# A change to a kernel

A Trainium2 kernel in Tile. Each change is traced through the code before it is run; then its result is given, and at the end why.

## The inputs

From the reference program:

~~~python
kernel_name = 'mk_seq_postln_d4_jaxref_r4_6b13e6'
~~~

The reference program's inputs, by name, type and shape:

~~~text
L0_attn_x: float32 [2, 1024, 1024]
L0_attn_Wqk_w: float32 [256, 1024]
L0_attn_Wqk_b: float32 [256]
L0_attn_Wv_w: float32 [128, 1024]
L0_attn_Wv_b: float32 [128]
L0_attn_Wo_w: float32 [1024, 128]
L0_attn_Wo_b: float32 [1024]
L0_ffn_up: float32 [16, 64, 256]
L0_ffn_down: float32 [16, 256, 64]
L0_ffn_perm: int32 [1024]
L1_attn_conv_w: float32 [3, 1024, 768]
L1_attn_conv_b: float32 [768]
L1_attn_wq: float32 [256, 16, 64]
L1_attn_bq: float32 [16, 64]
L1_attn_wk: float32 [256, 16, 64]
L1_attn_bk: float32 [16, 64]
L1_attn_wv: float32 [256, 16, 64]
L1_attn_bv: float32 [16, 64]
L1_attn_wo: float32 [16, 64, 256]
L1_attn_bo: float32 [256]
L1_attn_proj_w: float32 [256, 1024]
L1_attn_proj_b: float32 [1024]
L1_ffn_weight: float32 [1024, 1024]
L1_ffn_bias: float32 [1024]
L1_ffn_gate_w: float32 [8, 1024]
L1_ffn_in_channel_scale: float32 [8, 1024]
L1_ffn_out_channel_scale: float32 [8, 1024]
L2_attn_in_proj_w: float32 [1024, 4096]
L2_attn_conv_w: float32 [2048, 4]
L2_attn_conv_b: float32 [2048]
L2_attn_x_proj_w: float32 [96, 2048]
L2_attn_dt_proj_w: float32 [2048, 64]
L2_attn_dt_bias: float32 [2048]
L2_attn_A_log: float32 [2048, 16]
L2_attn_D_param: float32 [2048]
L2_attn_out_proj_w: float32 [1024, 2048]
L2_attn_dt_ln_w: float32 [64]
L2_attn_B_ln_w: float32 [16]
L2_attn_C_ln_w: float32 [16]
L2_ffn_w_packed: int32 [1024, 512]
L2_ffn_w_scales: float32 [1024, 8]
L2_ffn_perm: int32 [1024]
L2_ffn_bias: float32 [1024]
L3_attn_Wqkv: float32 [1024, 768]
L3_attn_bqkv: float32 [768]
L3_attn_Wo: float32 [256, 1024]
L3_attn_bo: float32 [1024]
L3_ffn_base_W: float32 [1024, 1024]
L3_ffn_base_b: float32 [1024]
L3_ffn_router_W: float32 [15, 1024]
L3_ffn_router_b: float32 [15]
L3_ffn_A: float32 [8, 16, 1024]
L3_ffn_B: float32 [8, 1024, 16]
L3_ffn_expert_map: int32 [15]
~~~

## The kernel

This version passes the check below. Parts that the changes do not touch are left out, as marked.

~~~python
import math
from contextlib import ExitStack
import concourse.bass as bass
import concourse.tile as tile
from concourse import mybir
from concourse.masks import make_identity
F = mybir.dt.float32
I = mybir.dt.int32
R = mybir.dt.float32r
AF = mybir.ActivationFunctionType
ALU = mybir.AluOpType
AX = mybir.AxisListType
PSUM = bass.MemoryType.PSUM
DRAM = bass.MemoryType.DRAM
P = 128
B = 2
S = 1024
D = 1024
NT = S // P
KD = D // P
HALF = 512
WB = 8
class Net:
    def __init__(self, ctx, tc, ins, out):
# ... lines 25 to 28 left out
        self.bp = ctx.enter_context(tc.tile_pool(name="bp", bufs=2))
# ... lines 30 to 35 left out
        self.x = c.tile([P, NT, D], F, name="x")
# ... lines 37 to 48 left out
    def nm(self, s):
        self.count += 1
        return f"{s}_{self.count}"
    def ps(self):
        return self.pp.tile([P, HALF], F, tag="ps", name=self.nm("ps"))
# ... lines 54 to 65 left out
    def row(self, name):
        t = self.bp.tile([P, D], F, tag="row", name=self.nm("row"))
        self.nc.sync.dma_start(t, self.i[name].partition_broadcast(P))
        return t
    def evac(self, out, in_):
# ... lines 71 to 73 left out
        else:
            self.nc.scalar.copy(out, in_)
# ... lines 76 to 103 left out
    def add_row(self, row, tt):
        self.nc.gpsimd.tensor_tensor(self.x[:, tt, :], self.x[:, tt, :], row, ALU.add)
# ... lines 106 to 162 left out
    def l0(self, b):
# ... lines 164 to 166 left out
        row = self.row("l0_bo")
        up = [self.w(i["l0_up"][j]) for j in range(2)]
        down = [self.w(i["l0_down"][j]) for j in range(2)]
        xd, yd = [[self.dp.tile([D, HALF], F, name=self.nm(n)) for _ in range(2)] for n in ("xd", "yd")]
        with self.tc.tile_pool(name=self.nm("l0a"), bufs=1) as lp, self.tc.tile_pool(name=self.nm("l0b"), bufs=2) as tp:
# ... lines 172 to 184 left out
            for tt in range(4):
                self.add_row(row, tt)
# ... lines 187 to 192 left out
            def qkv(s, th, scalar):
# ... lines 194 to 217 left out
                for a in range(2):
                    nc.scalar.copy(v[2 * th + a][:, :, :, 0:16], pv[:, 2 * a : 2 * a + 2])
# ... lines 220 to 284 left out
                    on = tp.tile([P, 16, 16], F, tag="on", name=self.nm("on"))
# ... lines 286 to 398 left out
            with self.tc.manual_schedule():
# ... lines 400 to 414 left out
                for tt in range(4, NT):
                    self.add_row(row, tt)
# ... lines 417 to 435 left out
    def l1_attn(self, b, yd, op):
        nc, i = self.nc, self.i
        row = self.row("l1_projb")
        with self.tc.tile_pool(name=self.nm("l1a"), bufs=1) as lp, self.tc.tile_pool(name=self.nm("l1s"), bufs=2) as spool:
# ... lines 440 to 453 left out
            bv = self.row("l1_bv")
            gate = self.param(op, "l1_gate", [P, KD, 32])
            qkv = lp.tile([P, 6, S], F, name=self.nm("qkv"))
            vh = lp.tile([P, 4, D], F, name=self.nm("vh"))
# ... lines 458 to 462 left out
            if b == 0:
                self.cvd = self.dp.tile([6, 2, P, D], F, name=self.nm("cvd"))
# ... lines 465 to 592 left out
            def attend(calls, per):
# ... lines 594 to 648 left out
                def outputs(n):
# ... lines 650 to 662 left out
                    nc.scalar.copy(qh[:, 4 * g : 4 * g + 4, tt * P : (tt + 1) * P], po.rearrange("p (a t) -> p a t", a=4))
# ... lines 664 to 726 left out
            with self.tc.manual_schedule():
# ... lines 728 to 732 left out
                for co in range(6):
# ... lines 734 to 738 left out
                    for tt in range(4 * co, min(4 * co + 4, NT)):
                        calls.append(lambda tt=tt: self.add_row(row, tt))
# ... lines 741 to 751 left out
    def l1_ffn(self, b, project, early):
        nc, i = self.nc, self.i
        row = self.row("l1_fb")
        with self.tc.tile_pool(name=self.nm("l1f"), bufs=1) as lp, self.tc.tile_pool(name=self.nm("l1t"), bufs=2) as tp:
            gate, ics, ocs = early
            ws = lp.tile([P, KD, D], R, name=self.nm("ws"))
            part = self.param(lp, "l1_part", [32, 4])
            rT = lp.tile([32, S], R, name=self.nm("rT"))
            ic, oc = [lp.tile([32, D], R, name=self.nm(n)) for n in ("ic", "oc")]
            parts, os = {}, {}
            def stack(out, in_, c):
                n = in_.shape[-1]
                hi = tp.tile([32, D], R, tag="ph", bufs=1, name=self.nm("ph"))[:, :n]
                t = tp.tile([32, D], F, tag="pt", bufs=1, name=self.nm("pt"))[:, :n]
                nc.scalar.copy(hi, in_)
# ... lines 767 to 771 left out
            def route(th):
                w = {}
                def logits():
                    w["l"] = tp.tile([P, HALF], F, tag="lT", bufs=1, name=self.nm("lT"))
                    nc.scalar.copy(w["l"], self.thin(gate, th))
# ... lines 777 to 802 left out
            def scale_in(tt):
                hi, lo = parts[tt] = [tp.tile([P, KD, P], R, tag=t, name=self.nm(t)) for t in ("hi", "lo")]
                for g in range(2):
                    ks = slice(4 * g, 4 * g + 4)
                    xs = self.xT[:, ks, 1 + tt * P : 1 + (tt + 1) * P]
                    nc.scalar.copy(hi[:, ks, :], xs)
                    nc.vector.tensor_tensor(lo[:, ks, :], xs, hi[:, ks, :].bitcast(F), ALU.subtract)
            def scale_out(tt):
                for nh in range(2):
# ... lines 812 to 816 left out
                    nc.scalar.copy(os[tt, nh], p)
# ... lines 818 to 827 left out
            with self.tc.manual_schedule():
# ... lines 829 to 851 left out
                self.add_row(row, 0)
                for n in range(NT):
                    if n + 1 < NT:
                        self.add_row(row, n + 1)
# ... lines 856 to 888 left out
    def l2_attn(self, b, ready, last):
# ... lines 890 to 893 left out
        with (
            self.tc.tile_pool(name=self.nm("l2a"), bufs=1) as lp,
            self.tc.tile_pool(name=self.nm("l2q"), bufs=3) as qp,
            self.tc.tile_pool(name=self.nm("l2t"), bufs=2) as tp,
        ):
# ... lines 899 to 913 left out
            for j in range(2):
                nc.scalar.copy(rep[:, 8 * j : 8 * j + 8, :].rearrange("p g n -> p (g n)"), self.w(i["l2_rep"][j]))
# ... lines 916 to 918 left out
            def tmp(tag, bufs=2, n=HALF):
                return tp.tile([P, n], F, tag=tag, bufs=bufs, name=self.nm(tag))
            def dram(tag, shape, dtype=F):
                return [[self.dp.tile(shape, dtype, name=self.nm(tag)) for _ in range(NCH)] for _ in range(2)]
            xcd, szd, yd = [dram(t, [P, HALF]) for t in ("xcd", "szd", "yd")]
            dxd = dram("dxd", [32, 4, HALF])
            ZB = 3
            px, norms, hl, hs, dA, py, xs = {}, {}, {}, {}, {}, {}, {}
            diag = {}
            late = {}
            def at(k, f, *args):
                late.setdefault(k, []).append((f, args))
            def l2_x(u, c, p):
                xp = tmp("xp", 1, HALF + 3)
                nc.scalar.copy(xp[:, 0:3], hist[:, c, :])
                nc.scalar.copy(xp[:, 3:], p)
                nc.scalar.copy(hist[:, c, :], xp[:, HALF:])
                nc.scalar.activation(p, xp[:, 0:HALF], AF.Identity, scale=cw[:, c, 0:1], bias=cb[:, c : c + 1])
                return xp
            def l2_taps(c, p, xp):
                for k in range(1, 4):
                    nc.vector.scalar_tensor_tensor(p, xp[:, k : k + HALF], cw[:, c, k : k + 1], p, ALU.mult, ALU.add)
            def l2_silu(u, c, p):
                acc = tmp("xo")
                self.other = True
                nc.scalar.activation(acc, p, AF.Silu)
                nc.sync.dma_start(xcd[u][c][:], acc)
                return acc
            def l2_px(u, c, acc):
                if c == 0:
                    px[u] = self.ps()
                nc.tensor.matmul(
                    px[u][:NF, :], wx[:, c * NF : (c + 1) * NF], acc, start=c == 0, stop=c == NCH - 1
                )
            quarter = []
            def l2_in(u, c):
                u0 = u * HALF
                p = self.ps()
                w = ready.pop(0) if ready else self.w(i["l2_in"][c])
                self.mm(p, [(w[:, k * P : (k + 1) * P], self.xcols(k, u0, HALF)) for k in range(KD)])
                if c:
                    l2_px(u, c - 1, xo.pop())
                elif u == 0:
                    last()
                xp = l2_x(u, c, p)
                l2_taps(c, p, xp)
                xo.append(l2_silu(u, c, p))
                if b == 0 and u == 0:
                    if c % 4 == 0:
                        quarter.append(self.l2_dequant(c // 4))
                    elif c % 4 < 3:
                        quarter[-1](c % 4 - 1)
            def l2_norm(u):
                raw = tmp("xo")
                nc.scalar.copy(raw[:NF, :], px.pop(u)[:NF, :])
                p = self.ps()
                for tt in range(4):
                    nc.tensor.transpose(
                        p[:, tt * NF : (tt + 1) * NF], raw[:NF, tt * P : (tt + 1) * P], self.ident[:NF, :NF]
                    )
                pn = tmp("pn", 1, 4 * NF)
                nc.scalar.activation(pn, p[:, : 4 * NF], AF.Square)
                ss = self.small([P, 4, 3], "ss")
                parts = ((0, NR), (NR, N), (NR + N, N))
                pnv, pv = [t.rearrange("p (t f) -> p t f", f=NF) for t in (pn, p[:, : 4 * NF])]
                for j, (lo, n) in enumerate(parts):
                    nc.vector.tensor_reduce(ss[:, :, j], pnv[:, :, lo : lo + n], AX.X, ALU.add)
                nc.vector.tensor_scalar(ss[:, :, 0:1], ss[:, :, 0:1], 1.0 / NR, 1e-6, ALU.mult, ALU.add)
                nc.vector.tensor_scalar(ss[:, :, 1:3], ss[:, :, 1:3], 1.0 / N, 1e-6, ALU.mult, ALU.add)
                rr = self.small([P, 4, 3], "rr")
                self.rsqrt(rr, ss)
                for tt in range(4):
                    for j, (lo, n) in enumerate(parts):
                        nc.vector.scalar_tensor_tensor(
                            pnv[:, tt, lo : lo + n], pv[:, tt, lo : lo + n], rr[:, tt, j : j + 1],
                            lnw[:, lo : lo + n], ALU.mult, ALU.mult,
                        )
                return pnv
            def l2_spread(u, pnv):
                pT = self.ps()
                for tt in range(4):
                    nc.tensor.transpose(pT[:NF, tt * P : (tt + 1) * P], pnv[:, tt, :], self.ident)
                dbc = tp.tile([NF + 1, HALF], F, tag="dbc", bufs=2, name=self.nm("dbc"))
                nc.scalar.copy(dbc[:NF, :], pT[:NF, :])
# ... lines 1003 to 1015 stand in the diff
                    p, wd[c // 8][: NF + 1, (c % 8) * P : (c % 8 + 1) * P], norms[u][0], start=True, stop=True
                )
                xs[u, c] = xc = tmp("xi")
                at(k + 3, nc.sync.dma_start, xc, xcd[u][c][:])
                e, one, lg = tmp("e", 1), tmp("one", 1), tmp("lg", 1)
                dt, dtx = lg, e
                rl = tmp("rl", 1)
                def act1():
                    nc.scalar.activation(rl, p, AF.Relu)
                    nc.scalar.activation(e, p, AF.Abs)
                    nc.scalar.activation(e, e, AF.Exp, scale=-1.0)
                def act2():
                    nc.scalar.activation(one, e, AF.Identity, bias=self.one)
                    nc.scalar.activation(lg, one, AF.Ln)
                    nc.scalar.activation(one, one, AF.Identity, bias=neg)
                def pool1():
                    nc.gpsimd.tensor_tensor(e, e, one, ALU.subtract)
                    nc.gpsimd.tensor_tensor(lg, lg, e, ALU.add)
                def sum1():
                    nc.gpsimd.tensor_tensor(dt, lg, rl, ALU.add)
                def times_x():
                    nc.gpsimd.tensor_tensor(dtx, dt, xc, ALU.mult)
                    for j in range(4):
                        nc.sync.dma_start(dxd[u][c][:, j, :], dtx[32 * j : 32 * j + 32, :])
                def parts():
                    hi, lo = hl[u, c] = [tp.tile([P, HALF], R, tag=t, bufs=2, name=self.nm(t)) for t in ("hi", "lo")]
                    nc.scalar.copy(hi, dt)
                    nc.gpsimd.tensor_tensor(lo, dt, hi.bitcast(F), ALU.subtract)
                for n, f in ((1, act1), (2, act2), (3, pool1), (4, sum1), (5, times_x), (7, parts)):
                    at(k + n, f)
            def of(k):
                return k // SL, k % SL // 8, k % 8 // 2, k % 2
            def rows(k):
                u, c, q, jj = of(k)
                h = qp.tile([P, 2, HALF], F, tag="h", bufs=9, name=self.nm("h"))
                src = dxd[u][c][8 * q : 8 * q + 8, 2 * jj : 2 * jj + 2, :].rearrange("d j t -> d (j t)")
                nc.sync.dma_start(
                    h.rearrange("p j t -> p (j t)"), src.unsqueeze(0).to_broadcast([N, 8, 2 * HALF])
                )
                hs[k] = h
            def times_b(k):
                nc.gpsimd.tensor_tensor(
                    hs[k], hs[k], norms[of(k)[0]][1].unsqueeze(1).to_broadcast([P, 2, HALF]), ALU.mult
                )
            def decay(k, m):
                u, c, q, jj = of(k)
                dA[k, m] = self.ps()
                for n in range(2):
                    nc.tensor.matmul(dA[k, m], rep[:, 8 * jj + 4 * m + q, :], hl[u, c][n], start=n == 0, stop=n == 1)
                g = 16 * c + 4 * q + 2 * jj + m
                nc.scalar.activation(dA[k, m], dA[k, m], AF.Exp, scale=A[:, g : g + 1])
            def scan(k, m):
                u, c, q, jj = of(k)
                g = 16 * c + 4 * q + 2 * jj + m
                nc.vector.tensor_tensor_scan(
                    hs[k][:, m, :], dA.pop((k, m)), hs[k][:, m, :], hst[:, g : g + 1] if u else 0.0, ALU.mult, ALU.add
                )
            def keep(k):
                u, c, q, jj = of(k)
                if u == 0:
                    g = 16 * c + 4 * q + 2 * jj
                    nc.scalar.copy(hst[:, g : g + 2], hs[k][:, :, HALF - 1])
            def times_c(k):
                nc.vector.tensor_tensor(
                    hs[k], hs[k], norms[of(k)[0]][3].unsqueeze(1).to_broadcast([P, 2, HALF]), ALU.mult
                )
            def states(k):
                u, c, q, _ = of(k)
                if q == 0:
                    py[u, c] = self.ps()
                    nc.tensor.matmul(py[u, c], diag.pop((u, c)), xs.pop((u, c)), start=True, stop=False)
                for j in range(4):
                    nc.tensor.matmul(
                        py[u, c][32 * j : 32 * j + 32, :], self.sel[:, q, :], hs[k - 1 + j // 2][:, j % 2, :],
                        start=False, stop=q == 3,
                    )
            def skip(u, c):
                diag[u, c] = tmp("dg", 1, P)
                nc.scalar.activation(diag[u, c], self.ident, AF.Identity, scale=dpar[:, c : c + 1])
            def y_in(k):
                u, c = k // SL, k % SL // 8
                sz = tmp("zs", 1)
# ... lines 1098 to 1114 left out
                            p, w["w"][:, k * P : (k + 1) * P], self.xcols(k, u0, HALF), start=k == 0, stop=k == KD - 1
                        )
                        if k == KD - 1:
                            def x():
                                w["x"] = l2_x(u, c, p)
                            at(now + 1, x)
                            at(now + 2, lambda: l2_taps(c, p, w["x"]))
                            def s():
                                w["s"] = l2_silu(u, c, p)
                                self.table()
                            at(now + 3, s)
                    return load, [(call, k) for k in range(KD)]
                return [one(u, c) for c in range(NCH)]
            def xproj(u):
                def one(c2):
                    w = {}
                    def load():
                        w["x"] = self.w()
                        for n in range(2):
                            nc.sync.dma_start(w["x"][:, n * HALF : (n + 1) * HALF], xcd[u][2 * c2 + n][:])
                    def call(n, now):
                        l2_px(u, 2 * c2 + n, w["x"][:, n * HALF : (n + 1) * HALF])
                        if 2 * c2 + n == NCH - 1:
                            at(now + 1, lambda: at(now + 3, l2_spread, u, l2_norm(u)))
                    return load, [(call, n) for n in range(2)]
                return [one(c2) for c2 in range(NCH // 2)]
            def gates(u):
                zs = []
                def one(c):
                    w = {}
                    def load():
                        w["w"] = self.w(i["l2_in"][16 + c])
                    def call(k, now):
                        if k == 0:
                            w["p"] = self.ps()
                        p = w["p"]
                        nc.tensor.matmul(
                            p, w["w"][:, k * P : (k + 1) * P], self.xcols(k, u * HALF, HALF), start=k == 0, stop=k == KD - 1
                        )
                        if k == KD - 1:
                            def z():
                                zs.append((c, tmp("zo", ZB)))
                                nc.scalar.copy(zs[-1][1], p)
                            at(now + 1, z)
                            if c % 2:
                                def silu():
                                    self.other = True
                                    for cc, zo in zs:
                                        nc.scalar.activation(zo, zo, AF.Silu)
                                        nc.sync.dma_start(szd[u][cc][:], zo)
                                    zs.clear()
                                    self.table()
                                at(now + 2, silu)
                    return load, [(call, k) for k in range(KD)]
                return [one(c) for c in range(NCH)]
            def outs(u):
                w = {}
                def load(nh, pr, c2):
                    wt = self.w(i["l2_out"][nh, c2])
                    y = self.w()[:, :HALF].rearrange("p (c t) -> p c t", c=2)
                    for cc in range(2):
                        nc.sync.dma_start(y[:, cc, :], yd[u][2 * c2 + cc][:, pr * 2 * P : (pr + 1) * 2 * P])
                    w["w", nh, pr, c2] = wt, y
                def call(nh, pr, c2, cc, t, now):
                    if c2 == 0 and cc == 0:
                        w[nh, pr, t] = self.ps()
                    p = w[nh, pr, t]
                    wt, y = w["w", nh, pr, c2]
                    last = c2 == NCH // 2 - 1 and cc == 1
                    nc.tensor.matmul(
                        p, y[:, cc, t * P : (t + 1) * P], wt[:, cc * HALF : (cc + 1) * HALF],
                        start=c2 == 0 and cc == 0, stop=last,
                    )
                    if last:
                        at(now + 1, self.add_x, 4 * u + 2 * pr + t, nh, p)
                gap = [(None,)] * 6
                return [
                    (
                        lambda v=(nh, pr, c2): load(*v),
                        gap * (c2 == 0) + [(call, nh, pr, c2, cc, t) for cc in range(2) for t in range(2)],
# ... lines 1195 to 1200 stand in the diff
            l2_px(0, NCH - 1, xo.pop())
            BEFORE = 23
            with self.tc.manual_schedule():
                todo, ahead = [], []
                def take(units, lead):
                    for n, (load, calls) in enumerate(units):
                        ahead.append((len(todo) - lead, load))
                        todo.extend(calls)
                take(gates(0), 20)
                take(ins(1), 20)
                z1 = gates(1)
                take(z1[:2], 20)
                take(xproj(1), 4)
                take(z1[2:], 20)
                taken = 0
                at(-BEFORE, lambda: at(4 - BEFORE, l2_spread, 0, l2_norm(0)))
                for k in range(-BEFORE, 2 * SL + 6):
                    if -16 <= k < 2 * SL - 16 and k % 8 == 0:
                        l2_dt((k + 16) // SL, (k + 16) % SL // 8, k)
                    if k == SL + 12:
                        take(outs(0), 8)
                    if k == -1 or k == SL:
                        l2_cr(max(k, 0) // SL)
                    n = 3 if k < -1 else 2 + (k % 8 == 0) if k < SL else 2 - (k % 4 == 3)
                    batch = []
                    for _ in range(n):
                        while ahead and ahead[0][0] <= taken:
                            ahead.pop(0)[1]()
                        if taken < len(todo):
                            batch.append(todo[taken])
                            taken += 1
                    def pe(last=False):
                        while batch and (last or len(batch) > n - 1):
                            f, *args = batch.pop(0)
                            if f:
                                f(*args, k)
                    live = 0 <= k < 2 * SL
                    if 0 <= k + 6 < 2 * SL:
                        rows(k + 6)
                    if 0 <= k + 2 < 2 * SL:
                        times_b(k + 2)
                    if 0 <= k - 1 < 2 * SL:
                        keep(k - 1)
                    pe()
                    for m in range(2):
                        if live:
                            scan(k, m)
                        if 0 <= k + 1 < 2 * SL:
                            decay(k + 1, m)
                        if m:
                            break
                        if k % 2 == 1 and 0 <= k - 2 < 2 * SL:
                            states(k - 2)
                        for f, args in late.pop(k, []):
                            f(*args)
                        pe(True)
                    if 0 <= k - 1 < 2 * SL:
                        times_c(k - 1)
                    if live and k % 8 == 4:
                        v = y_in(k)
                        at(k + 6, lambda k=k, v=v: y_out(k, v))
                    if live and k % 8 == 0:
                        skip(k // SL, k % SL // 8)
                while late:
                    for f, args in late.pop(min(late)):
                        f(*args)
        return yd[1]
    def l2_dequant(self, c):
        nc, i = self.nc, self.i
        if c == 0:
            self.wq = self.dp.tile([D, D], F, name=self.nm("wq"))
        idx = self.small([P, 2], "idx", I)
        nc.sync.dma_start(idx, i["l2_perm"][:, c, :])
        sc = self.w()
        for g in range(2):
            nc.sync.dma_start(sc[64 * g : 64 * g + 64, :], i["l2_scales"][2 * c + g].partition_broadcast(64))
        pk = self.w().bitcast(I)
        nc.sync.dma_start(pk, i["l2_packed"][c * P : (c + 1) * P, :])
        def rows(s):
            f = self.w()
# ... lines 1281 to 1293 left out
    def late(self, b, yd):
        nc, i = self.nc, self.i
        NCH, NR = 16, 15
        rows = {"l2_fb": self.row("l2_fb"), "l3_bo": self.row("l3_bo")}
        with self.tc.tile_pool(name=self.nm("l3a"), bufs=1) as lp, self.tc.tile_pool(name=self.nm("l3p"), bufs=2) as tp:
# ... lines 1299 to 1314 left out
            before = lp.tile([P, NR, NR], F, name=self.nm("before"))
# ... lines 1316 to 1322 left out
            wb = self.param(lp, "l3_B", [P, D])
# ... lines 1324 to 1326 left out
            def turn_x(tt, row):
                self.to_xT(tt)
                nc.gpsimd.tensor_tensor(self.x[:, tt, :], self.x[:, tt, :], row, ALU.add)
# ... lines 1330 to 1435 left out
            def route(th):
                lT = tp.tile([P, HALF], F, tag="lT", bufs=1, name=self.nm("lT"))
                nc.scalar.copy(lT, self.thin(rw, th))
# ... lines 1439 to 1489 left out
            with self.tc.manual_schedule():
# ... lines 1491 to 1515 left out
                row = self.row("l3_fb")
                wo = [self.w(i["l3_wo"][k]) for k in range(2)]
                wa = lp.tile([P, D], F, name=self.nm("wa"))
# ... lines 1519 to 1521 left out
                for n in range(1, NT + 1):
# ... lines 1523 to 1532 left out
                    if n >= 7:
                        turn_x(n - 7, row)
                self.ln_scale(2)
                join(wo, 3)
                turn_x(2, row)
                self.ln_scale(3)
                mix(1)
                turn_x(3, row)
# ... lines 1541 to 1547 left out
                for n in range(NT):
# ... lines 1549 to 1556 left out
                    for tt in late:
                        turn_x(tt, row)
# ... lines 1559 to 1570 left out
def net_kernel(tc, ins, out):
    with ExitStack() as ctx:
# ... lines 1573 to 1575 left out
        for b in range(B):
            for tt in range(4):
                net.to_xT(tt)
            with tc.tile_pool(name=net.nm("l1o"), bufs=1) as op:
                w = net.l1_ffn(b, *net.l1_attn(b, net.l0(b), op))
            net.late(b, net.l2_attn(b, *w))
def layouts(g):
# ... lines 1583 to 1587 left out
    def wide(w):
        return rows(np.concatenate([w, np.zeros((32 - w.shape[0], D), np.float32)]).T, 8)[0].reshape(P, KD, 32)
# ... lines 1590 to 1592 left out
    w = g("L0_attn_Wqk_w").reshape(P, 2, D)
# ... lines 1594 to 1650 left out
    o["l3_A"] = rows(g("L3_ffn_A").reshape(P, D).T, 8)[0]
# ... lines 1652 to 1654 left out
def kernel(**inputs):
# ... lines 1656 to 1664 left out
    out = nc.dram_tensor("out", (B, S, D), F, kind="ExternalOutput").ap()
# ... lines 1666 to 1669 left out
~~~

## The check

Each version is built for the chip and then run in the instruction-level simulator with its race detector on. The run must end, and the outputs must be finite and agree with the reference within bounds. A version can fail by a data race, a semaphore race, a deadlock, NaN or inf, wrong values, a read of memory that it has not written, or a refusal by the build. The simulator fills memory that was never written with NaN and refuses most reads of bytes that still belong to an earlier tile. Tile gives a tile its slot at its first write; tiles of one tag take their slots in the order in which the code first writes them, while other ready work may be reordered; a deadlock over slots is found when the kernel is built.

## Change 1, to the kernel above

~~~diff
--- before.py
+++ after.py
@@ -1003,13 +1003,12 @@
                 nc.gpsimd.memset(dbc[NF : NF + 1, :], 1.0)
                 bcd = self.dp.tile([2 * N, HALF], F, name=self.nm("bcd"))
                 nc.sync.dma_start(bcd[:], dbc[NR:NF, :])
-                br, cr = tmp("br"), tmp("cr", 1)
+                br, cr = tmp("br"), crs[:, u * HALF : (u + 1) * HALF]
                 for t, r0 in ((br, 0), (cr, N)):
                     nc.sync.dma_start(t, bcd[r0 : r0 + N, :].unsqueeze(1).to_broadcast([N, 8, HALF]))
                 norms[u] = [dbc, br, cr, None]
             def l2_cr(u):
-                norms[u][3] = self.ps()
-                nc.scalar.copy(norms[u][3], norms[u][2])
+                norms[u][3] = norms[u][2]
             def l2_dt(u, c, k):
                 p = self.ps()
                 nc.tensor.matmul(
@@ -1195,6 +1194,7 @@
                     )
                     for pr in range(2) for nh in range(2) for c2 in range(NCH // 2)
                 ]
+            crs = self.bp.tile([P, D], F, tag="row", name=self.nm("row"))
             xo = []
             for c in range(NCH):
                 l2_in(0, c)
~~~

### Trace

1. The hunks in order.
- `l2_spread`: `cr` changes from `tmp("cr", 1)`, a [128, 512] fp32 tile in `tp`, to `crs[:, u * HALF : (u + 1) * HALF]`, columns 0:512 for u=0 and 512:1024 for u=1.
- `l2_cr`: the PSUM tile from `self.ps()` and the ScalarE copy go; `norms[u][3]` becomes the same access as `norms[u][2]`.
- Before `xo = []`: `crs` is a [P, D] fp32 tile from `bp`, tag "row", which has 2 slots.

2. Is `crs` bound when `l2_spread` reads it? It is a closure variable, assigned before the `l2_in(0, c)` loop. The first `l2_spread` comes from `at(-BEFORE, lambda: at(4 - BEFORE, l2_spread, 0, l2_norm(0)))`, so at k = -19 in the schedule loop. The name is bound well before that.

3. Do the "row" slots rotate without a cycle? The printed first writes for b=0 run `l0_bo`, `l1_projb`, `l1_bv`, `l1_fb`, `crs`, `l2_fb`, `l3_bo`, `l3_fb`. With two slots, `crs` needs `l1_bv` (or an older one) finished while `l1_fb` may remain live. `l1_bv` belongs to `l1_attn`, whose instructions all precede `l2_attn`. If `last()`, whose body is left out, still reads `l1_fb`, that occupies only the other slot.
After it, `l2_fb` takes the `l1_fb` slot, and `l3_bo` waits for the last read of `crs`, the `times_c` of k-1 = 2*SL-1. That is inside `l2_attn`, ahead of `late` in the code. Nothing in `l2_attn` depends on `l3_bo`, so the wait points backwards only. For b=1 `l0_bo` and its successors follow `l3_fb`, the same pattern.

4. Space: "row" slots are already [128, 1024] fp32, so `bp` keeps its size; `tp` loses one 2048-byte slot, and one PSUM tile per u is no longer requested. No growth.

5. Is the DMA destination legal? `nc.sync.dma_start(t, bcd[r0 : r0 + N, :].unsqueeze(1).to_broadcast([N, 8, HALF]))` moves 16*8*512 = 65536 elements; the slice has 128*512 = 65536. The source is three-dimensional against a two-dimensional destination, as with `br`. What is new is a row pitch of 1024 elements against a run of 512. Splitting 128 partitions into 16 by 8 gives partition 8n+d regardless of that pitch, and each run of 512 stays in its row: columns 0:512 or 512:1024. No column leaves the tile.

6. Who writes the bytes `times_c` reads? For u=0: `bcd` is written from `dbc[NR:NF, :]`, then the DMA at k=-19 fills columns 0:512 on all 128 partitions. At k=-1 `l2_cr(0)` only aliases; the first `times_c(0)` is at loop k=1. For u=1: `xproj(1)` reaches `l2_spread(1)`, which sets `norms[1]`; at k=SL `l2_cr(1)` aliases columns 512:1024; the first u=1 `times_c` is at k=SL+1. The removed copy used to carry the wait on the DMA; now VectorE reads the DMA's tile directly, and Tile derives that read-after-write from the tile access.

7. Does the u=1 write damage u=0 reads? While u=0 `times_c` reads columns 0:512 up to loop k=SL, the second DMA writes 512:1024. The bytes are disjoint: 0..2047 and 2048..4095 per partition. If dependencies were taken tile-wide, the DMA would merely wait for earlier reads; no later instruction is needed by them.

8. Is the new operand legal for VectorE? `nc.vector.tensor_tensor(hs[k], hs[k], norms[...][3].unsqueeze(1).to_broadcast([P, 2, HALF]), ALU.mult)` now has two SBUF fp32 inputs, both starting at partition 0, hence the same quadrant; the Trainium skill's VectorE page names differing start quadrants as the hazard, which is absent. GpSimd's `times_b` reads SBUF too; the SBUF page makes that an exclusive port lock, which costs time and does not change data.

9. Values: the removed ScalarE copy was fp32 to fp32, so C reaches the multiply unchanged. Removing one long-lived "ps" tile only shortens PSUM occupancy; `decay`, `states` and `outs` keep their own tiles and order. The neighbouring ScalarE instructions took nothing else from the copy.

10. Weighing: no fault follows from the printed lines. The riskiest new access is the DMA into half of `crs` in a shared "row" slot; disjoint column halves and the backward-only slot order close it. Residual doubt is the unequal-rank DMA into a strided slice and the left-out lines. The forecast is that the check passes.

Verdict before the run: it passes the check (chance of passing: 88 in 100).

### Result

The version passed the check. It also gave the right result on a Trainium2 chip.

## Why change 1 passed

A near version deadlocked:

~~~text
DeadlockException: Deadlock detected!
Tile cr_2134_9075 (needed by I-9077, InstDMACopy from kernel.py::1008) is waiting for a slot of tag 'cr' of pool 'l2t_1257' (bufs=1); all of that tag's slots are held by cr_1505_6013.
If the tiles on a line above must be live at the same time, raise bufs= for their tag or give some of them another tag.
  line 1665, in kernel: with tile.TileContext(nc) as tc:
~~~

From that version to this one:

~~~diff
--- before.py
+++ after.py
@@ -1004,5 +1004,5 @@
                 bcd = self.dp.tile([2 * N, HALF], F, name=self.nm("bcd"))
                 nc.sync.dma_start(bcd[:], dbc[NR:NF, :])
-                br, cr = tmp("br"), tmp("cr", 1)
+                br, cr = tmp("br"), crs[:, u * HALF : (u + 1) * HALF]
                 for t, r0 in ((br, 0), (cr, N)):
                     nc.sync.dma_start(t, bcd[r0 : r0 + N, :].unsqueeze(1).to_broadcast([N, 8, HALF]))
@@ -1195,4 +1195,5 @@
                     for pr in range(2) for nh in range(2) for c2 in range(NCH // 2)
                 ]
+            crs = self.bp.tile([P, D], F, tag="row", name=self.nm("row"))
             xo = []
             for c in range(NCH):
~~~

The easiest break is the lifetime of C. `norms[u][3] = norms[u][2]` makes `times_c` read the tile that the DMA filled, so C for u=0 stays in use until `times_c` at loop k=SL. `l2_spread(1)` comes from `xproj(1)`, whose calls are taken earlier in the same loop, and it writes C for u=1 while those reads are still to come. The exact trip rests on `NCH` and `SL`, whose definitions are left out.

In the near version both were `tmp("cr", 1)`. The message says so: `cr_2134_9075`, needed by a DMA, waits for a slot of tag 'cr' (bufs=1) held by `cr_1505_6013`. The pair is named; that they are u=1 and u=0 follows from the printed code, since each `l2_attn` opens its own `l2t` pool and the printed calls of `l2_spread` are one for each u. The holder's last readers, `times_c` on VectorE, need `h` tiles whose loads in `rows` stand later in `nc.sync`'s `manual_schedule` order than the waiting DMA, so neither moves.

The line that prevents it is `crs[:, u * HALF : (u + 1) * HALF]`: both halves belong to one tile, already holding its slot, and their columns are disjoint, so the second write needs no new slot. The rule, that a one-slot tag cannot hold two live tiles, comes from the message.

In the original kernel `nc.scalar.copy(norms[u][3], norms[u][2])` at k=-1 and k=SL moved C to PSUM; the copy at k=-1 was the last read of the u=0 tile, so its slot was free before the u=1 tile needed it.

The trace in hindsight. The forecast was right. Steps 6 and 7 decided it: C for u=0 is read to loop k=SL, and the u=1 DMA writes bytes 2048..4095 against 0..2047, in a tile already allocated. Step 7 did not name the one-slot wait that the near version met. Step 3 settled the "row" rotation by the printed order, with the body of `last()` left out. The pass settles its doubt about the strided DMA destination of unequal rank, on the simulator and in the reported chip run.

To carry over. When a copy that freed a one-slot tile is removed and its readers move to the tile itself, compare the last such read with the next first write of that tag in the fixed order. Two halves of one tile avoid the slot wait if their bytes are disjoint.
